# A change to a kernel

A Trainium2 kernel in Tile for eight cores. Each change is traced through the code before it is run; then its result is given, and at the end why.

## The inputs

From the reference program:

~~~python
kernel_name = 'mk_adj_resnorm_d1_adj_r2_11efc2'
_drawn_inputs = setup_float32
def setup_float32(seed: int=0):
    np.random.seed(seed)
    _w = jnp.asarray
    def _rec_inputs():
        import jax
        import jax.numpy as jnp
        _gk = jax.random.key(0)
        x = -0.0005207 + 1.001 * jax.random.normal(jax.random.fold_in(_gk, 1), (4096, 256), jnp.float32)
        _w = (1.0 + jnp.arange(4096, dtype=jnp.float32)) ** (-0.5)
        _w = _w / _w.mean()
        _pij = jnp.clip(0.00195312 * _w[:, None] * _w[None, :], 0.0, 1.0)
        _a = jax.random.uniform(jax.random.fold_in(_gk, 2), (4096, 4096)) < _pij
        _af = _a.astype(jnp.float32)
        adj = _af
        return (x, adj)
    x, adj = _rec_inputs()
    def _L0_gnn_setup():
        import jax, jax.numpy as jnp
        import numpy as np
        N = 2048
        INPUT_DIM = 256
        KEY_DIM = 64
        OUT_DIM = 256
        N_HEADS = 8
        def _xavier_normal(key, shape, gain):
            fan_in, fan_out = (shape[-2], shape[-1])
            std = gain * (2.0 / (fan_in + fan_out)) ** 0.5
            return jax.random.normal(key, shape, dtype=jnp.float32) * std
        key = jax.random.key(0)
        kx, ka, kk, kq, kv, ko = jax.random.split(key, 6)
        gain = 2.0 ** 0.5
        node_matrix = jax.random.normal(kx, (N, INPUT_DIM), dtype=jnp.float32)
        adjacency_matrix = jax.random.randint(ka, (N, N), 0, 2).astype(jnp.float32)
        Wks = _xavier_normal(kk, (N_HEADS, INPUT_DIM, KEY_DIM), gain)
        Wqs = _xavier_normal(kq, (N_HEADS, INPUT_DIM, KEY_DIM), gain)
        Wvs = _xavier_normal(kv, (N_HEADS, INPUT_DIM, KEY_DIM), gain)
        Wo = _xavier_normal(ko, (N_HEADS, KEY_DIM, OUT_DIM), gain)
        return {'node_matrix': node_matrix, 'adjacency_matrix': adjacency_matrix, 'Wks': Wks, 'Wqs': Wqs, 'Wvs': Wvs, 'Wo': Wo}
    _L0_gnn_all = _L0_gnn_setup()
    _L0_gnn_in = {k: v for k, v in _L0_gnn_all.items() if k in ('Wks', 'Wqs', 'Wvs', 'Wo')}
    del _L0_gnn_all
    return {'x': x, 'adj': adj, 'L0_gnn_Wks': _L0_gnn_in['Wks'], 'L0_gnn_Wqs': _L0_gnn_in['Wqs'], 'L0_gnn_Wvs': _L0_gnn_in['Wvs'], 'L0_gnn_Wo': _L0_gnn_in['Wo']}
def setup_float32(seed=0):
    import zlib
    import numpy as np
    out = dict(_drawn_inputs(seed))
    spreads = {}
    factors = {}
    for name, (base, spread) in spreads.items():
        noise = np.random.default_rng([zlib.crc32(name.encode()), seed]).standard_normal(out[name].shape)
        drawn = base * np.exp(spread * noise) if base else spread * noise
        out[name] = jnp.asarray(drawn.astype(out[name].dtype))
    for name, factor in factors.items():
        out[name] = (out[name] * factor).astype(out[name].dtype)
    return out
def setup_inputs():
    return {k: jnp.asarray(v).astype(jnp.bfloat16) for k, v in setup_float32(0).items()}
~~~

## The kernel

This version passes the check below.

~~~python
import concourse.bass as bass
from concourse import mybir
from concourse.masks import make_identity
dt = mybir.dt
ALU = mybir.AluOpType
ACTF = mybir.ActivationFunctionType
AX = mybir.AxisListType
BF, F32 = dt.bfloat16, dt.float32
BIG = 1.0e16
def input_shard_spec():
    return {}
def kernel(tc, ins, outs):
    nc = tc.nc
    x, adj = ins["x"], ins["adj"]
    wk, wq, wv, wo = (ins["L0_gnn_" + n] for n in ("Wks", "Wqs", "Wvs", "Wo"))
    out = outs[0]
    pid = nc.partition_id()
    adj_q = adj[:, :].rearrange("(k l p) m -> p l k m", k=16, p=8)
    x_q = x[:, :].rearrange("(k l p) d -> p l k d", k=16, p=8)
    with tc.sbuf_pool(name="per", bufs=1) as per:
        ident = per.tile([128, 128], BF, name="ident")
        make_identity(nc, ident[:])
        rep = per.tile([128, 8, 8, 16], BF, name="rep")
        A = per.tile([128, 4, 4096], BF, name="A")
        xq = per.tile([128, 4, 256], BF, name="xq")
        GT = per.tile([128, 2, 32, 8, 16], BF, name="GT")
        YT = per.tile([128, 2, 8, 512], BF, name="YT")
        wv_s = per.tile([128, 2, 8, 64], BF, name="wv_s")
        wo_s = per.tile([128, 4, 256], BF, name="wo_s")
        for t in range(4):
            for j in range(8):
                eng = (nc.sync, nc.scalar)[j % 2]
                eng.dma_start(out=xq[16 * j : 16 * j + 16, t, :], in_=x_q[bass.ds(pid, 1), t * 8 + j, :, :])
        for t in range(4):
            for j in range(8):
                eng = (nc.sync, nc.scalar)[j % 2]
                eng.dma_start(out=A[16 * j : 16 * j + 16, t, :], in_=adj_q[bass.ds(pid, 1), t * 8 + j, :, :])
        for c in range(2):
            nc.sync.dma_start(out=wv_s[:, c, :, :], in_=wv[:, c * 128 : (c + 1) * 128, :].rearrange("h d k -> d h k"))
        nc.scalar.dma_start(out=wo_s[:], in_=wo[:, :, :].rearrange("(a b) k o -> (b k) a o", b=2))
        for j in range(8):
            for h in range(8):
                nc.scalar.mul(rep[:, j, h, :], ident[:, 16 * j : 16 * j + 16], BIG)
        for t in range(4):
            for k in range(16):
                v = A[:, t, 256 * k : 256 * k + 256].rearrange("p (l s) -> p l s", s=8)[:, 8 * t : 8 * t + 8, bass.ds(pid, 1)]
                e = ident[:].rearrange("p (j k) -> p j k", k=16)[:, :, k : k + 1]
                nc.vector.tensor_tensor(out=v, in0=v, in1=e, op=ALU.max)
        with tc.sbuf_pool(name="pre", bufs=1) as pre, tc.psum_pool(name="prep", bufs=2) as pp:
            wq_s = pre.tile([128, 2, 8, 64], BF, name="wq_s")
            wk_s = pre.tile([128, 2, 8, 64], BF, name="wk_s")
            for c in range(2):
                nc.sync.dma_start(out=wq_s[:, c, :, :], in_=wq[:, c * 128 : (c + 1) * 128, :].rearrange("h d k -> d h k"))
                nc.scalar.dma_start(out=wk_s[:, c, :, :], in_=wk[:, c * 128 : (c + 1) * 128, :].rearrange("h d k -> d h k"))
            wkT = pre.tile([128, 4, 2, 128], BF, name="wkT")
            xqT = pre.tile([128, 2, 512], BF, name="xqT")
            QT = pre.tile([128, 4, 512], BF, name="QT")
            for c in range(2):
                pt = pp.tile([128, 4, 128], BF, name="pt")
                for t in range(4):
                    nc.tensor.transpose(pt[:, t, :], xq[:, t, c * 128 : (c + 1) * 128], ident[:])
                nc.vector.tensor_copy(out=xqT[:, c, :], in_=pt[:].rearrange("p a b -> p (a b)"))
            for c in range(2):
                pt = pp.tile([128, 4, 128], BF, name="pt")
                for a in range(4):
                    nc.tensor.transpose(pt[:, a, :], wk_s[:, c, 2 * a : 2 * a + 2, :].rearrange("p a b -> p (a b)"), ident[:])
                nc.vector.tensor_copy(out=wkT[:, :, c, :], in_=pt[:])
            for a in range(4):
                pq = pp.tile([128, 512], F32, name="pq")
                for c in range(2):
                    nc.tensor.matmul(pq[:], lhsT=wq_s[:, c, 2 * a : 2 * a + 2, :].rearrange("p a b -> p (a b)"), rhs=xqT[:, c, :], start=c == 0, stop=c == 1)
                nc.scalar.mul(QT[:, a, :], pq[:], 0.125)
            for h in range(8):
                o = 64 * (h % 2)
                for c in range(2):
                    pg = pp.tile([128, 512], F32, name="pg")
                    nc.tensor.matmul(pg[:], lhsT=wkT[o : o + 64, h // 2, c, :], rhs=QT[o : o + 64, h // 2, :], start=True, stop=True)
                    eng = nc.vector if c else nc.scalar
                    (nc.vector.tensor_copy if c else nc.scalar.copy)(GT[:, c, :, h, :], pg[:].rearrange("p (l k) -> p l k", k=16))
        dense(tc, x, A, GT, YT, rep, ident)
        with tc.sbuf_pool(name="post", bufs=1) as post, tc.psum_pool(name="postp", bufs=2) as pp:
            ZT = post.tile([128, 4, 512], BF, name="ZT")
            for a in range(4):
                pz = pp.tile([128, 512], F32, name="pz")
                for b in range(2):
                    for c in range(2):
                        nc.tensor.matmul(pz[64 * b : 64 * b + 64, :], lhsT=wv_s[:, c, 2 * a + b, :], rhs=YT[:, c, 2 * a + b, :], start=c == 0, stop=c == 1)
                nc.vector.tensor_copy(out=ZT[:, a, :], in_=pz[:])
            mhalf = post.tile([128, 1], F32, name="mhalf")
            nc.vector.memset(mhalf[:], -0.5)
            mine = post.tile([128, 4, 256], BF, name="mine")
            for t in range(4):
                po = pp.tile([128, 256], F32, name="po")
                for a in range(4):
                    nc.tensor.matmul(po[:], lhsT=ZT[:, a, t * 128 : (t + 1) * 128], rhs=wo_s[:, a, :], start=a == 0, stop=a == 3)
                r = post.tile([128, 256], F32, name="r", bufs=2)
                nc.vector.tensor_tensor(out=r[:], in0=po[:], in1=xq[:, t, :], op=ALU.add)
                st = post.tile([128, 6], F32, name="st", bufs=2)
                mv = post.tile([128, 2], F32, name="mv", bufs=2)
                nc.vector.bn_stats(out=st[:], in_=r[:])
                nc.vector.bn_aggr(out=mv[:], in_=st[:])
                rs = post.tile([128, 1], F32, name="rs", bufs=2)
                nc.gpsimd.tensor_scalar(rs[:], mv[:, 1:2], 1e-5, None, ALU.add)
                nc.gpsimd.tensor_tensor(out=rs[:], in0=rs[:], in1=mhalf[:], op=ALU.pow)
                nc.vector.tensor_scalar(mine[:, t, :], r[:], mv[:, 0:1], rs[:], ALU.subtract, ALU.mult)
            every = post.tile([128, 8, 1024], BF, name="every")
            with tc.collective(replica_groups=[list(range(8))], shared_outs=[every[:]], sems=1) as cc:
                (recv,) = cc.sems
                cc.remote_dma_broadcast_einops(every[:], mine[:].rearrange("p a b -> p (a b)"), remote_sem=recv, repeat="R p f -> S p R f")
                cc.wait_inc(recv, 16, acquire=[every[:]])
            o5 = out[:, :].rearrange("(k t j r) d -> j k r t d", k=16, t=4, j=8)
            for j in range(8):
                for r in range(8):
                    eng = (nc.sync, nc.scalar)[r % 2]
                    eng.dma_start(out=o5[j, :, r, :, :], in_=every[16 * j : 16 * j + 16, r, :].rearrange("p (t d) -> p t d", t=4))
def dense(tc, x, A, GT, YT, rep, ident):
    nc = tc.nc
    with tc.sbuf_pool(name="dn", bufs=1) as dn, tc.psum_pool(name="dnp", bufs=2) as pp:
        X = dn.tile([128, 32, 256], BF, name="X")
        XT = dn.tile([128, 2, 4096], BF, name="XT")
        nc.sync.dma_start(out=X[:], in_=x[:, :].rearrange("(c p) d -> p c d", p=128))
        nc.vector.tensor_scalar(A[:], A[:], -1.0, None, ALU.add)
        for half in range(2):
            for b in range(8):
                pt = pp.tile([128, 4, 128], BF, name="pt")
                for i in range(4):
                    nc.tensor.transpose(pt[:, i, :], X[:, 4 * b + i, half * 128 : half * 128 + 128], ident[:])
                nc.vector.tensor_copy(out=XT[:, half, 512 * b : 512 * b + 512], in_=pt[:].rearrange("p a b -> p (a b)"))
        S = dn.tile([128, 4096], F32, name="S")
        P = dn.tile([128, 4096], BF, name="P")
        PT = dn.tile([128, 32, 128], BF, name="PT")
        mx8 = dn.tile([128, 8], F32, name="mx8")
        nm = dn.tile([128, 1], F32, name="nm")
        sm = dn.tile([128, 1], F32, name="sm")
        rc = dn.tile([128, 1], F32, name="rc")
        for t in range(4):
            with tc.For_i(0, 8, 1) as j:
                for b in range(8):
                    ps = pp.tile([128, 512], F32, name="ps")
                    for c in range(2):
                        g = GT[:, c, 8 * t : 8 * t + 8, :, :].rearrange("p l h k -> p l (h k)")[:, bass.ds(j, 1), :].rearrange("p l f -> p (l f)")
                        nc.tensor.matmul(ps[:], lhsT=g, rhs=XT[:, c, 512 * b : 512 * b + 512], start=c == 0, stop=False)
                    rj = rep[:].rearrange("p l h k -> p l (h k)")[:, bass.ds(j, 1), :].rearrange("p l f -> p (l f)")
                    nc.tensor.matmul(ps[:], lhsT=rj, rhs=A[:, t, 512 * b : 512 * b + 512], start=False, stop=True)
                    nc.scalar.copy(S[:, 512 * b : 512 * b + 512], ps[:])
                    nc.vector.reduce_max(out=mx8[:, b : b + 1], in_=ps[:], axis=AX.X)
                nc.vector.tensor_reduce(out=nm[:], in_=mx8[:], axis=AX.X, op=ALU.max, negate=True)
                nc.scalar.activation(P[:], S[:], ACTF.Exp, bias=nm[:], accum_out=sm[:])
                nc.vector.reciprocal(rc[:], sm[:])
                nc.vector.tensor_scalar(P[:], P[:], rc[:], None, ALU.mult)
                for b in range(8):
                    pt = pp.tile([128, 4, 128], BF, name="pt")
                    for i in range(4):
                        nc.tensor.transpose(pt[:, i, :], P[:, (4 * b + i) * 128 : (4 * b + i + 1) * 128], ident[:])
                    nc.vector.tensor_copy(out=PT[:, 4 * b : 4 * b + 4, :], in_=pt[:])
                py = pp.tile([128, 2, 128], F32, name="py")
                for c in range(2):
                    for b in range(32):
                        nc.tensor.matmul(py[:, c, :], lhsT=X[:, b, c * 128 : c * 128 + 128], rhs=PT[:, b, :], start=b == 0, stop=b == 31)
                for c in range(2):
                    nc.vector.tensor_copy(
                        out=YT[:, c, :, 128 * t : 128 * t + 128].rearrange("p h (l k) -> p h l k", k=16)[:, :, bass.ds(j, 1), :],
                        in_=py[:, c, :].rearrange("p (h l k) -> p h l k", l=1, k=16),
                    )
~~~

## The check

Each version is built for the chip and then run in the instruction-level simulator with its race detector on. The run must end, and the outputs must be finite and agree with the reference within bounds. A version can fail by a data race, a semaphore race, a deadlock, NaN or inf, wrong values, a read of memory that it has not written, or a refusal by the build. The simulator fills memory that was never written with NaN and refuses most reads of bytes that still belong to an earlier tile. Tile gives a tile its slot at its first write; tiles of one tag take their slots in the order in which the code first writes them, while other ready work may be reordered; a deadlock over slots is found when the kernel is built. The race detector takes semaphore waits and drains, with what follows from them, as order. Queue order serves between TensorE's matmuls and transposes, except in the row-tile case below; on another engine it does not order a compute instruction's write after an earlier compute instruction's read, whatever the distance. It also counts as data races, when nothing orders them, two engines on one PSUM bank and 32-partition quadrant, reads included; two matmuls from different row tiles of one tiling mode into one bank and quadrant; and two Pool instructions in which different Q7 cores both read or both write the same 16 partitions, the cores being counted from each operand's start partition. A wait on an engine's compute instruction covers its earlier compute instructions. Most reads of SBUF or PSUM bytes last written under another tensor's name are refused, padding included.

## Change 1, to the kernel above

~~~diff
--- before.py
+++ after.py
@@ -1,164 +1,431 @@
+import ml_dtypes
+import numpy as np
 import concourse.bass as bass
 from concourse import mybir
-from concourse.masks import make_identity
 dt = mybir.dt
 ALU = mybir.AluOpType
 ACTF = mybir.ActivationFunctionType
 AX = mybir.AxisListType
-BF, F32 = dt.bfloat16, dt.float32
+BF, F32, I32, U32 = dt.bfloat16, dt.float32, dt.int32, dt.uint32
 BIG = 1.0e16
+BLOCKS = ((0, 512, 40), (512, 1024, 32), (1536, 1024, 24), (2560, 1024, 24), (3584, 512, 16))
+NCAND = sum(b[2] for b in BLOCKS)
+MAIN, SEG = 32, 72
 def input_shard_spec():
     return {}
+def groups_of_rows():
+    deg = np.minimum(256.0 / np.sqrt(1.0 + 8.0 * np.arange(512)), 256.0) + 1.0
+    tot, cnt = np.zeros(32), np.zeros(32, int)
+    g, k = np.zeros(512, int), np.zeros(512, int)
+    for n in range(512):
+        free = [l for l in range(32) if cnt[l] < 16]
+        l = min(free, key=lambda i: (tot[i] + (16 - cnt[i]) * 5.0, i))
+        g[n], k[n] = l, cnt[l]
+        tot[l] += deg[n]
+        cnt[l] += 1
+    return g, k
+def constants():
+    bf = ml_dtypes.bfloat16
+    g, k = groups_of_rows()
+    n = np.arange(512)
+    perm = np.zeros((128, 4, 512), np.float32)
+    perm[n % 128, n // 128, 16 * g + k] = 1
+    q = 16 * g + k
+    permT = np.zeros((128, 4, 512), np.float32)
+    permT[q % 128, q // 128, n] = 1
+    ind = np.zeros((128, 4, 32), np.float32)
+    ind[n % 128, n // 128, g] = 2.0**k
+    p = np.arange(128)
+    sel = np.zeros((128, 4, 2, 8, 16), np.float32)
+    for t in range(4):
+        for lq in range(8):
+            for kk in range(16):
+                sel[p % 32 == 8 * t + lq, t, kk // 8, lq, kk] = 1
+    msk = np.zeros((128, 4, 32), np.float32)
+    msk[p, p // 32, :] = 1
+    rep = np.zeros((128, 8, 8, 16), np.float32)
+    for h in range(8):
+        rep[p, p // 16, h, p % 16] = -BIG
+    ident = np.eye(128, dtype=np.float32)
+    bits = np.zeros((128, NCAND + 1), np.int32)
+    o = 0
+    for start, _, cap in BLOCKS:
+        bits[:, o : o + cap] = 0x40000000 | (start // 512) << 2
+        o += cap
+    bits[:, :NCAND] |= (p // 32)[:, None]
+    bits[:, NCAND] = 1 << (p % 8)
+    iota = np.broadcast_to(np.arange(256, dtype=np.float32), (128, 256))
+    first = np.concatenate([ind.reshape(128, -1), ident], 1).astype(bf)
+    rest = np.concatenate([a.reshape(128, -1) for a in (perm, sel, msk, rep, permT)], 1).astype(bf)
+    return first, rest, np.ascontiguousarray(bits), np.ascontiguousarray(iota)
 def kernel(tc, ins, outs):
     nc = tc.nc
     x, adj = ins["x"], ins["adj"]
     wk, wq, wv, wo = (ins["L0_gnn_" + n] for n in ("Wks", "Wqs", "Wvs", "Wo"))
     out = outs[0]
     pid = nc.partition_id()
-    adj_q = adj[:, :].rearrange("(k l p) m -> p l k m", k=16, p=8)
-    x_q = x[:, :].rearrange("(k l p) d -> p l k d", k=16, p=8)
+    c_first, c_rest, c_bits, c_iota = constants()
+    d_first = nc.inline_tensor(c_first, name="c_first")
+    d_rest = nc.inline_tensor(c_rest, name="c_rest")
+    d_bits = nc.inline_tensor(c_bits, name="c_bits")
+    d_iota = nc.inline_tensor(c_iota, name="c_iota")
+    adj_n = adj[:, :].rearrange("(u p r) m -> r p u m", u=4, r=8)
+    x_n = x[:, :].rearrange("(u p r) d -> r p u d", u=4, r=8)
     with tc.sbuf_pool(name="per", bufs=1) as per:
-        ident = per.tile([128, 128], BF, name="ident")
-        make_identity(nc, ident[:])
-        rep = per.tile([128, 8, 8, 16], BF, name="rep")
-        A = per.tile([128, 4, 4096], BF, name="A")
-        xq = per.tile([128, 4, 256], BF, name="xq")
-        GT = per.tile([128, 2, 32, 8, 16], BF, name="GT")
+        first = per.tile([128, 256], BF, name="first")
+        rest = per.tile([128, c_rest.shape[1]], BF, name="rest")
+        bits = per.tile([128, NCAND + 1], I32, name="bits")
+        iota = per.tile([128, 256], F32, name="iota")
+        A = [per.tile([128, 4, cols], BF, name=f"A{b}") for b, (_, cols, _) in enumerate(BLOCKS)]
+        xn = per.tile([128, 4, 256], BF, name="xn")
+        GT = per.tile([128, 2, 32, 128], BF, name="GT")
         YT = per.tile([128, 2, 8, 512], BF, name="YT")
+        wq_s = per.tile([128, 2, 8, 64], BF, name="wq_s")
+        wk_s = per.tile([128, 2, 8, 64], BF, name="wk_s")
         wv_s = per.tile([128, 2, 8, 64], BF, name="wv_s")
         wo_s = per.tile([128, 4, 256], BF, name="wo_s")
-        for t in range(4):
-            for j in range(8):
-                eng = (nc.sync, nc.scalar)[j % 2]
-                eng.dma_start(out=xq[16 * j : 16 * j + 16, t, :], in_=x_q[bass.ds(pid, 1), t * 8 + j, :, :])
-        for t in range(4):
-            for j in range(8):
-                eng = (nc.sync, nc.scalar)[j % 2]
-                eng.dma_start(out=A[16 * j : 16 * j + 16, t, :], in_=adj_q[bass.ds(pid, 1), t * 8 + j, :, :])
+        nc.scalar.dma_start(out=first[:], in_=d_first[:, :])
+        for b, (start, cols, _) in enumerate(BLOCKS):
+            nc.sync.dma_start(out=A[b][:], in_=adj_n[bass.ds(pid, 1), :, :, start : start + cols])
+            if b == 0:
+                nc.scalar.dma_start(out=iota[:], in_=d_iota[:, :])
+                nc.scalar.dma_start(out=bits[:], in_=d_bits[:, :])
+                nc.scalar.dma_start(out=xn[:], in_=x_n[bass.ds(pid, 1), :, :, :])
+                nc.scalar.dma_start(out=rest[:, 0:2048], in_=d_rest[:, 0:2048])
         for c in range(2):
-            nc.sync.dma_start(out=wv_s[:, c, :, :], in_=wv[:, c * 128 : (c + 1) * 128, :].rearrange("h d k -> d h k"))
+            nc.scalar.dma_start(out=wq_s[:, c, :, :], in_=wq[:, c * 128 : (c + 1) * 128, :].rearrange("h d k -> d h k"))
+            nc.scalar.dma_start(out=wk_s[:, c, :, :], in_=wk[:, c * 128 : (c + 1) * 128, :].rearrange("h d k -> d h k"))
+        nc.scalar.dma_start(out=rest[:, 2048:], in_=d_rest[:, 2048:])
+        for c in range(2):
+            nc.scalar.dma_start(out=wv_s[:, c, :, :], in_=wv[:, c * 128 : (c + 1) * 128, :].rearrange("h d k -> d h k"))
         nc.scalar.dma_start(out=wo_s[:], in_=wo[:, :, :].rearrange("(a b) k o -> (b k) a o", b=2))
-        for j in range(8):
-            for h in range(8):
-                nc.scalar.mul(rep[:, j, h, :], ident[:, 16 * j : 16 * j + 16], BIG)
-        for t in range(4):
-            for k in range(16):
-                v = A[:, t, 256 * k : 256 * k + 256].rearrange("p (l s) -> p l s", s=8)[:, 8 * t : 8 * t + 8, bass.ds(pid, 1)]
-                e = ident[:].rearrange("p (j k) -> p j k", k=16)[:, :, k : k + 1]
-                nc.vector.tensor_tensor(out=v, in0=v, in1=e, op=ALU.max)
-        with tc.sbuf_pool(name="pre", bufs=1) as pre, tc.psum_pool(name="prep", bufs=2) as pp:
-            wq_s = pre.tile([128, 2, 8, 64], BF, name="wq_s")
-            wk_s = pre.tile([128, 2, 8, 64], BF, name="wk_s")
-            for c in range(2):
-                nc.sync.dma_start(out=wq_s[:, c, :, :], in_=wq[:, c * 128 : (c + 1) * 128, :].rearrange("h d k -> d h k"))
-                nc.scalar.dma_start(out=wk_s[:, c, :, :], in_=wk[:, c * 128 : (c + 1) * 128, :].rearrange("h d k -> d h k"))
-            wkT = pre.tile([128, 4, 2, 128], BF, name="wkT")
-            xqT = pre.tile([128, 2, 512], BF, name="xqT")
-            QT = pre.tile([128, 4, 512], BF, name="QT")
-            for c in range(2):
-                pt = pp.tile([128, 4, 128], BF, name="pt")
-                for t in range(4):
-                    nc.tensor.transpose(pt[:, t, :], xq[:, t, c * 128 : (c + 1) * 128], ident[:])
-                nc.vector.tensor_copy(out=xqT[:, c, :], in_=pt[:].rearrange("p a b -> p (a b)"))
-            for c in range(2):
-                pt = pp.tile([128, 4, 128], BF, name="pt")
+        ind = first[:, 0:128].rearrange("p (u l) -> p u l", u=4)
+        ident = first[:, 128:256]
+        perm = rest[:, 0:2048].rearrange("p (u q) -> p u q", u=4)
+        sel = rest[:, 2048:3072].rearrange("p (t h f) -> p t h f", t=4, h=2)
+        msk = rest[:, 3072:3200].rearrange("p (s r) -> p s r", s=4)
+        rep = rest[:, 3200:4224].rearrange("p (l f) -> p l f", l=8)
+        permT = rest[:, 4224:6272].rearrange("p (t n) -> p t n", t=4)
+        ovf = per.tile([128, 8], F32, name="ovf")
+        idxM = per.tile([128, 4, 32], U32, name="idxM")
+        idxS = per.tile([128, 16], U32, name="idxS")
+        B4 = per.tile([128, 4, 192], BF, name="B4")
+        B0 = per.tile([128, 512], BF, name="B0")
+        with tc.sbuf_pool(name="fast", bufs=1) as fs, tc.psum_pool(name="fastp", bufs=2) as pp:
+            for b, (start, cols, _) in enumerate(BLOCKS):
+                for u in range(4):
+                    lo, hi = max(start, 1024 * u), min(start + cols, 1024 * u + 1024)
+                    if lo < hi:
+                        v = A[b][:, u, lo - start : hi - start].rearrange("p (n r) -> p n r", r=8)[:, :, bass.ds(pid, 1)]
+                        e = ident[:, (lo - 1024 * u) // 8 : (hi - 1024 * u) // 8].unsqueeze(2)
+                        nc.vector.tensor_tensor(out=v, in0=v, in1=e, op=ALU.max)
+            cand = fs.tile([128, NCAND], F32, name="cand")
+            o = 0
+            for b, (start, cols, cap) in enumerate(BLOCKS):
+                n = cols // 4
+                pw = pp.tile([128, 256], F32, name="pw", tag="a")
+                av = A[b][:].rearrange("p u (i s) -> p u i s", s=4)
+                for s in range(4):
+                    for u in range(4):
+                        nc.tensor.matmul(pw[32 * s : 32 * s + 32, 0:n], lhsT=ind[:, u, :], rhs=av[:, u, :, s], start=u == 0, stop=u == 3, tile_position=(0, 32 * s))
+                key = fs.tile([128, 256], F32, name="key", bufs=2)
+                nc.vector.scalar_tensor_tensor(key[:, 0:n], pw[:, 0:n], 256.0, iota[:, 0:n], ALU.mult, ALU.add)
+                for r in range(cap // 8):
+                    m8 = cand[:, o : o + 8]
+                    nc.vector.max(out=m8, in_=key[:, 0:n])
+                    if r < cap // 8 - 1:
+                        nc.vector.match_replace(out=key[:, 0:n], in_to_replace=m8, in_values=key[:, 0:n], imm_value=-1.0)
+                    o += 8
+                nc.vector.tensor_scalar(ovf[:, b : b + 1], cand[:, o - 1 : o], 256.0, None, ALU.is_ge)
+            ki = fs.tile([128, NCAND], I32, name="ki")
+            nc.vector.tensor_copy(out=ki[:], in_=cand[:])
+            k2 = fs.tile([128, NCAND], I32, name="k2")
+            nc.vector.scalar_tensor_tensor(k2[:], ki[:], 5, bits[:, 0:NCAND], ALU.logical_shift_left, ALU.bitwise_or)
+            srt = fs.tile([128, 128], I32, name="srt")
+            k2f, srtf = k2[:].bitcast(F32), srt[:].bitcast(F32)
+            for r in range(16):
+                nc.vector.max(out=srtf[:, 8 * r : 8 * r + 8], in_=k2f)
+                if r < 15:
+                    nc.vector.match_replace(out=k2f, in_to_replace=srtf[:, 8 * r : 8 * r + 8], in_values=k2f, imm_value=0.0)
+                if r == 3:
+                    nodes(nc, fs, srt[:, 0:32], 128, 32, "m", idxM[:, 0:1, :])
+                if r == 8:
+                    c3 = fs.tile([32, 4, 40], F32, name="c3")
+                    for s in range(4):
+                        nc.gpsimd.tensor_copy(out=c3[:, s, :], in_=srtf[32 * s : 32 * s + 32, 32:72])
+                    c3v = c3[:].rearrange("p s r -> p (s r)")
+                    sp = fs.tile([32, 64], I32, name="sp")
+                    spf = sp[:].bitcast(F32)
+                    for q in range(8):
+                        nc.vector.max(out=spf[:, 8 * q : 8 * q + 8], in_=c3v)
+                        if q < 7:
+                            nc.vector.match_replace(out=c3v, in_to_replace=spf[:, 8 * q : 8 * q + 8], in_values=c3v, imm_value=0.0)
+                    st = fs.tile([32, 2, 32], U32, name="st")
+                    nodes(nc, fs, sp[:], 32, 64, "s", st[:])
+                    stv = st[:].rearrange("p a (x y) -> p a x y", y=2)
+                    for par in range(2):
+                        for hi in range(2):
+                            d = 64 * par + 32 * hi
+                            nc.vector.tensor_copy(out=idxS[d : d + 32, :], in_=stv[:, hi, :, par])
+            nodes(nc, fs, srt[:, 32:128], 128, 96, "x", idxM[:, 1:4, :])
+            lim = float(np.array([0x40000000 | 1 << 13], np.int32).view(np.float32)[0])
+            nc.vector.tensor_scalar(ovf[:, 5:6], srtf[:, 127:128], lim, None, ALU.is_ge)
+            nc.vector.tensor_scalar(ovf[:, 6:7], srtf[:, SEG : SEG + 1], lim, None, ALU.is_ge)
+            nc.vector.memset(ovf[:, 7:8], 0.0)
+            nc.vector.tensor_scalar(ovf[0:32, 7:8], spf[:, 63:64], lim, None, ALU.is_ge)
+            for s in range(4):
+                nc.vector.memset(ovf[32 * s : 32 * s + 1, 6:8], 0.0)
+            ovr = fs.tile([128, 1], BF, name="ovr")
+            nc.vector.tensor_reduce(out=ovr[:], in_=ovf[:], axis=AX.X, op=ALU.max)
+            pov = pp.tile([1, 1], F32, name="pov", tag="c")
+            ones = fs.tile([128, 1], BF, name="ones")
+            nc.vector.memset(ones[:], 1.0)
+            nc.tensor.matmul(pov[:], lhsT=ovr[:], rhs=ones[:], start=True, stop=True)
+            ovi = per.tile([1, 1], I32, name="ovi")
+            nc.vector.tensor_copy(out=ovi[:], in_=pov[:])
+            wkT = fs.tile([128, 4, 2, 128], BF, name="wkT")
+            xqT = fs.tile([128, 2, 512], BF, name="xqT")
+            QT = fs.tile([128, 4, 512], BF, name="QT")
+            for c in range(2):
+                pt = pp.tile([128, 512], F32, name="pt", tag="b")
+                for u in range(4):
+                    nc.tensor.matmul(pt[:], lhsT=xn[:, u, c * 128 : (c + 1) * 128], rhs=perm[:, u, :], start=u == 0, stop=u == 3)
+                nc.scalar.copy(xqT[:, c, :], pt[:])
+            for c in range(2):
+                pt = pp.tile([128, 4, 128], BF, name="pt2", tag="b")
                 for a in range(4):
-                    nc.tensor.transpose(pt[:, a, :], wk_s[:, c, 2 * a : 2 * a + 2, :].rearrange("p a b -> p (a b)"), ident[:])
-                nc.vector.tensor_copy(out=wkT[:, :, c, :], in_=pt[:])
+                    nc.tensor.transpose(pt[:, a, :], wk_s[:, c, 2 * a : 2 * a + 2, :].rearrange("p a b -> p (a b)"), ident)
+                nc.scalar.copy(wkT[:, :, c, :], pt[:])
             for a in range(4):
-                pq = pp.tile([128, 512], F32, name="pq")
+                pq = pp.tile([128, 512], F32, name="pq", tag="b")
                 for c in range(2):
                     nc.tensor.matmul(pq[:], lhsT=wq_s[:, c, 2 * a : 2 * a + 2, :].rearrange("p a b -> p (a b)"), rhs=xqT[:, c, :], start=c == 0, stop=c == 1)
                 nc.scalar.mul(QT[:, a, :], pq[:], 0.125)
             for h in range(8):
-                o = 64 * (h % 2)
+                d = 64 * (h % 2)
                 for c in range(2):
-                    pg = pp.tile([128, 512], F32, name="pg")
-                    nc.tensor.matmul(pg[:], lhsT=wkT[o : o + 64, h // 2, c, :], rhs=QT[o : o + 64, h // 2, :], start=True, stop=True)
-                    eng = nc.vector if c else nc.scalar
-                    (nc.vector.tensor_copy if c else nc.scalar.copy)(GT[:, c, :, h, :], pg[:].rearrange("p (l k) -> p l k", k=16))
-        dense(tc, x, A, GT, YT, rep, ident)
+                    pg = pp.tile([128, 512], F32, name="pg", tag="b")
+                    nc.tensor.matmul(pg[:], lhsT=wkT[d : d + 64, h // 2, c, :], rhs=QT[d : d + 64, h // 2, :], start=True, stop=True)
+                    nc.scalar.copy(GT[:, c, :, 16 * h : 16 * h + 16], pg[:].rearrange("p (l k) -> p l k", k=16))
+            pb = pp.tile([128, 4, 128], F32, name="pb", tag="c")
+            spread(nc, fs, srt[:, 0:32], 128, 32, sel, msk, pb, "m")
+            unset(nc, fs, pb[:], bits[:, NCAND : NCAND + 1], B4[:, :, 0:128], [128, 4, 128], "m")
+            pb = pp.tile([128, 4, 64], F32, name="pb2", tag="c")
+            spread(nc, fs, sp[:], 32, 64, sel, None, pb, "s")
+            unset(nc, fs, pb[:], bits[:, NCAND : NCAND + 1], B4[:, :, 128:192], [128, 4, 64], "s")
+            nc.vector.tensor_copy(out=B0[:, 0:128], in_=B4[:, 0, 0:128])
+            pb = pp.tile([128, 3, 128], F32, name="pb3", tag="c")
+            for i in range(3):
+                spread(nc, fs, srt[:, 32 + 32 * i : 64 + 32 * i], 128, 32, sel, msk, pb[:, i : i + 1, :], "m", ts=(0,))
+            unset(nc, fs, pb[:], bits[:, NCAND : NCAND + 1], B0[:, 128:512].rearrange("p (a b) -> p a b", a=3), [128, 3, 128], "x")
+            def gather(idx, name, bufs):
+                t = fs.tile([128, 256], BF, name=name, bufs=bufs)
+                nc.gpsimd.indirect_dma_start(out=t[:], out_offset=None, in_=x[:, :], in_offset=bass.IndirectOffsetOnAxis(ap=idx, axis=0))
+                return t
+            for pr in range(16):
+                gs = [2 * pr, 2 * pr + 1] if pr else [1]
+                xm = {l: gather(idxM[:, 0, l : l + 1], f"xm{l % 2}", 3) for l in gs}
+                xs = gather(idxS[:, pr : pr + 1], "xs", 3)
+                pt = pp.tile([128, 2, 3, 128], BF, name="ptx", tag="a")
+                for c in range(2):
+                    for l in gs:
+                        nc.tensor.transpose(pt[:, c, l % 2, :], xm[l][:, c * 128 : c * 128 + 128], ident)
+                    nc.tensor.transpose(pt[:, c, 2, :], xs[:, c * 128 : c * 128 + 128], ident)
+                g0 = gs[0] % 2
+                XT = fs.tile([128, 2, 2, 192], BF, name="XT", bufs=2)
+                nc.scalar.copy(XT[:, :, g0:2, 0:128], pt[:, :, g0:2, :])
+                nc.scalar.copy(XT[:, :, :, 128:192], pt[:, :, 2, :].rearrange("p c (g r) -> p c g r", g=2))
+                ps = pp.tile([128, 2, 192], F32, name="ps", tag="b")
+                for l in gs:
+                    for c in range(2):
+                        nc.tensor.matmul(ps[:, l % 2, :], lhsT=GT[:, c, l, :], rhs=XT[:, c, l % 2, :], start=c == 0, stop=False)
+                    nc.tensor.matmul(ps[:, l % 2, :], lhsT=rep[:, l % 8, :], rhs=B4[:, l // 8, :], start=False, stop=True)
+                nm = fs.tile([128, 2], F32, name="nm", bufs=2)
+                nc.vector.tensor_reduce(out=nm[:, g0:2], in_=ps[:, g0:2, :], axis=AX.X, op=ALU.max, negate=True)
+                P = fs.tile([128, 2, 192], BF, name="P", bufs=2)
+                sm = fs.tile([128, 2], F32, name="sm", bufs=2)
+                for l in gs:
+                    i = l % 2
+                    nc.scalar.activation(P[:, i, :], ps[:, i, :], ACTF.Exp, bias=nm[:, i : i + 1], accum_out=sm[:, i : i + 1])
+                nc.vector.reciprocal(sm[:, g0:2], sm[:, g0:2])
+                for l in gs:
+                    i = l % 2
+                    nc.vector.tensor_scalar(P[:, i, :], P[:, i, :], sm[:, i : i + 1], None, ALU.mult)
+                pt = pp.tile([128, 3, 128], BF, name="ptp", tag="c")
+                PT = fs.tile([128, 3, 128], BF, name="PT", bufs=2)
+                for l in gs:
+                    i = l % 2
+                    nc.tensor.transpose(pt[:, i, :], P[:, i, 0:128], ident)
+                    nc.tensor.transpose(pt[64 * i : 64 * i + 64, 2, :], P[:, i, 128:192], ident)
+                if g0 == 0:
+                    nc.vector.tensor_copy(out=PT[:], in_=pt[:])
+                else:
+                    nc.vector.tensor_copy(out=PT[:, 1, :], in_=pt[:, 1, :])
+                    nc.vector.tensor_copy(out=PT[64:128, 2, :], in_=pt[64:128, 2, :])
+                py = pp.tile([128, 2, 2, 128], F32, name="py", tag="d")
+                for l in gs:
+                    i = l % 2
+                    for c in range(2):
+                        nc.tensor.matmul(py[:, c, i, :], lhsT=xm[l][:, c * 128 : c * 128 + 128], rhs=PT[:, i, :], start=True, stop=False)
+                        nc.tensor.matmul(py[:, c, i, :], lhsT=xs[64 * i : 64 * i + 64, c * 128 : c * 128 + 128], rhs=PT[64 * i : 64 * i + 64, 2, :], start=False, stop=True)
+                for c in range(2):
+                    dst = YT[:, c, :, 32 * pr + 16 * g0 : 32 * pr + 32].rearrange("p h (g k) -> p h g k", k=16)
+                    src = py[:, c, g0:2, :].rearrange("p g (h k) -> p h g k", k=16)
+                    (nc.vector.tensor_copy if c else nc.scalar.copy)(dst, src)
+            xg = [gather(idxM[:, i, 0:1], f"xg{i}", 1) for i in range(4)]
+            XT = fs.tile([128, 2, 512], BF, name="XT0")
+            for c in range(2):
+                pt = pp.tile([128, 512], BF, name="ptx", tag="a")
+                for i in range(4):
+                    nc.tensor.transpose(pt[:, 128 * i : 128 * i + 128], xg[i][:, c * 128 : c * 128 + 128], ident)
+                nc.scalar.copy(XT[:, c, :], pt[:])
+            ps = pp.tile([128, 512], F32, name="ps0", tag="b")
+            for c in range(2):
+                nc.tensor.matmul(ps[:], lhsT=GT[:, c, 0, :], rhs=XT[:, c, :], start=c == 0, stop=False)
+            nc.tensor.matmul(ps[:], lhsT=rep[:, 0, :], rhs=B0[:], start=False, stop=True)
+            nm = fs.tile([128, 1], F32, name="nm0")
+            sm = fs.tile([128, 1], F32, name="sm0")
+            P = fs.tile([128, 512], BF, name="P0")
+            nc.vector.tensor_reduce(out=nm[:], in_=ps[:], axis=AX.X, op=ALU.max, negate=True)
+            nc.scalar.activation(P[:], ps[:], ACTF.Exp, bias=nm[:], accum_out=sm[:])
+            nc.vector.reciprocal(sm[:], sm[:])
+            nc.vector.tensor_scalar(P[:], P[:], sm[:], None, ALU.mult)
+            pt = pp.tile([128, 4, 128], BF, name="ptp0", tag="c")
+            for i in range(4):
+                nc.tensor.transpose(pt[:, i, :], P[:, 128 * i : 128 * i + 128], ident)
+            PT = fs.tile([128, 4, 128], BF, name="PT0")
+            nc.vector.tensor_copy(out=PT[:], in_=pt[:])
+            py = pp.tile([128, 2, 128], F32, name="py0", tag="d")
+            for c in range(2):
+                for i in range(4):
+                    nc.tensor.matmul(py[:, c, :], lhsT=xg[i][:, c * 128 : c * 128 + 128], rhs=PT[:, i, :], start=i == 0, stop=i == 3)
+            for c in range(2):
+                nc.vector.tensor_copy(out=YT[:, c, :, 0:16], in_=py[:, c, :].rearrange("p (h k) -> p h k", k=16))
+        full = nc.values_load(ovi[0:1, 0:1], min_val=0, max_val=128)
+        with tc.If(full > 0):
+            dense(tc, x, A, GT, YT, perm, ident)
         with tc.sbuf_pool(name="post", bufs=1) as post, tc.psum_pool(name="postp", bufs=2) as pp:
+            mhalf = post.tile([128, 1], F32, name="mhalf")
+            nc.vector.memset(mhalf[:], -0.5)
             ZT = post.tile([128, 4, 512], BF, name="ZT")
             for a in range(4):
                 pz = pp.tile([128, 512], F32, name="pz")
                 for b in range(2):
                     for c in range(2):
                         nc.tensor.matmul(pz[64 * b : 64 * b + 64, :], lhsT=wv_s[:, c, 2 * a + b, :], rhs=YT[:, c, 2 * a + b, :], start=c == 0, stop=c == 1)
-                nc.vector.tensor_copy(out=ZT[:, a, :], in_=pz[:])
-            mhalf = post.tile([128, 1], F32, name="mhalf")
-            nc.vector.memset(mhalf[:], -0.5)
-            mine = post.tile([128, 4, 256], BF, name="mine")
+                (nc.vector.tensor_copy if a % 2 else nc.scalar.copy)(ZT[:, a, :], pz[:])
+            og = post.tile([128, 4, 256], BF, name="og")
             for t in range(4):
                 po = pp.tile([128, 256], F32, name="po")
                 for a in range(4):
                     nc.tensor.matmul(po[:], lhsT=ZT[:, a, t * 128 : (t + 1) * 128], rhs=wo_s[:, a, :], start=a == 0, stop=a == 3)
-                r = post.tile([128, 256], F32, name="r", bufs=2)
-                nc.vector.tensor_tensor(out=r[:], in0=po[:], in1=xq[:, t, :], op=ALU.add)
+                (nc.vector.tensor_copy if t % 2 else nc.scalar.copy)(og[:, t, :], po[:])
+            mine = post.tile([128, 4, 256], BF, name="mine")
+            mv = post.tile([128, 4, 2], F32, name="mv")
+            rs = post.tile([128, 4], F32, name="rs")
+            r = post.tile([128, 4, 256], F32, name="r")
+            for u in range(4):
+                po = pp.tile([128, 256], F32, name="po")
+                for t in range(4):
+                    nc.tensor.matmul(po[:], lhsT=permT[:, t, u * 128 : u * 128 + 128], rhs=og[:, t, :], start=t == 0, stop=t == 3)
+                nc.vector.tensor_tensor(out=r[:, u, :], in0=po[:], in1=xn[:, u, :], op=ALU.add)
                 st = post.tile([128, 6], F32, name="st", bufs=2)
-                mv = post.tile([128, 2], F32, name="mv", bufs=2)
-                nc.vector.bn_stats(out=st[:], in_=r[:])
-                nc.vector.bn_aggr(out=mv[:], in_=st[:])
-                rs = post.tile([128, 1], F32, name="rs", bufs=2)
-                nc.gpsimd.tensor_scalar(rs[:], mv[:, 1:2], 1e-5, None, ALU.add)
-                nc.gpsimd.tensor_tensor(out=rs[:], in0=rs[:], in1=mhalf[:], op=ALU.pow)
-                nc.vector.tensor_scalar(mine[:, t, :], r[:], mv[:, 0:1], rs[:], ALU.subtract, ALU.mult)
+                nc.vector.bn_stats(out=st[:], in_=r[:, u, :])
+                nc.vector.bn_aggr(out=mv[:, u, :], in_=st[:])
+            nc.gpsimd.tensor_scalar(rs[:], mv[:, :, 1], 1e-5, None, ALU.add)
+            nc.gpsimd.tensor_tensor(out=rs[:], in0=rs[:], in1=mhalf[:].to_broadcast([128, 4]), op=ALU.pow)
+            for u in range(4):
+                nc.vector.tensor_scalar(mine[:, u, :], r[:, u, :], mv[:, u, 0:1], rs[:, u : u + 1], ALU.subtract, ALU.mult)
             every = post.tile([128, 8, 1024], BF, name="every")
             with tc.collective(replica_groups=[list(range(8))], shared_outs=[every[:]], sems=1) as cc:
                 (recv,) = cc.sems
                 cc.remote_dma_broadcast_einops(every[:], mine[:].rearrange("p a b -> p (a b)"), remote_sem=recv, repeat="R p f -> S p R f")
                 cc.wait_inc(recv, 16, acquire=[every[:]])
-            o5 = out[:, :].rearrange("(k t j r) d -> j k r t d", k=16, t=4, j=8)
-            for j in range(8):
-                for r in range(8):
-                    eng = (nc.sync, nc.scalar)[r % 2]
-                    eng.dma_start(out=o5[j, :, r, :, :], in_=every[16 * j : 16 * j + 16, r, :].rearrange("p (t d) -> p t d", t=4))
-def dense(tc, x, A, GT, YT, rep, ident):
+            ov = out[:, :].rearrange("(u p r) d -> u p r d", u=4, r=8)
+            for u in range(4):
+                (nc.sync if u % 2 else nc.scalar).dma_start(out=ov[u], in_=every[:, :, 256 * u : 256 * u + 256])
+def nodes(nc, pool, keys, p, n, tag, dst):
+    t1 = pool.tile([p, n], I32, name="t1" + tag)
+    t2 = pool.tile([p, n], I32, name="t2" + tag)
+    t3 = pool.tile([p, n], I32, name="t3" + tag)
+    nc.vector.tensor_scalar(t1[:], keys, 0x1C, 7, ALU.bitwise_and, ALU.logical_shift_left)
+    nc.vector.tensor_scalar(t2[:], keys, 0x1FE0, 3, ALU.bitwise_and, ALU.logical_shift_right)
+    nc.vector.scalar_tensor_tensor(t3[:], keys, 3, t2[:], ALU.bitwise_and, ALU.bitwise_or)
+    nc.vector.tensor_tensor(out=t1[:], in0=t1[:], in1=t3[:], op=ALU.add)
+    nc.vector.transpose(out=dst.rearrange("p a l -> p (a l)"), in_=t1[:].bitcast(U32))
+def spread(nc, pool, keys, p, n, sel, msk, dst, tag, ts=(0, 1, 2, 3)):
+    wb = pool.tile([p, 2, n], I32, name="wb" + tag, bufs=2)
+    nc.vector.tensor_scalar(wb[:, 0, :], keys, 13, 255, ALU.logical_shift_right, ALU.bitwise_and)
+    nc.vector.tensor_scalar(wb[:, 1, :], keys, 21, 255, ALU.logical_shift_right, ALU.bitwise_and)
+    if msk is None:
+        w = pool.tile([p, 2, n], BF, name="w" + tag)
+        nc.vector.tensor_copy(out=w[:], in_=wb[:])
+    else:
+        w = pool.tile([p, 2, 4 * n], BF, name="w" + tag, bufs=2)
+        for i in range(2):
+            nc.vector.tensor_tensor(
+                out=w[:, i, :].rearrange("p (s r) -> p s r", s=4),
+                in0=wb[:, i, :].unsqueeze(1).to_broadcast([p, 4, n]),
+                in1=msk,
+                op=ALU.mult,
+            )
+    for j, t in enumerate(ts):
+        for i in range(2):
+            nc.tensor.matmul(dst[:, j, :], lhsT=sel[0:p, t, i, :], rhs=w[:, i, :], start=i == 0, stop=i == 1)
+def unset(nc, pool, src, bit, dst, shape, tag):
+    a = pool.tile(shape, I32, name="ua" + tag)
+    nc.vector.tensor_copy(out=a[:], in_=src)
+    nc.vector.tensor_scalar(a[:], a[:], bit, None, ALU.bitwise_and)
+    nc.vector.tensor_scalar(dst, a[:], 0.0, None, ALU.is_equal)
+def dense(tc, x, A, GT, YT, perm, ident):
     nc = tc.nc
     with tc.sbuf_pool(name="dn", bufs=1) as dn, tc.psum_pool(name="dnp", bufs=2) as pp:
         X = dn.tile([128, 32, 256], BF, name="X")
-        XT = dn.tile([128, 2, 4096], BF, name="XT")
+        XT = dn.tile([128, 2, 4096], BF, name="dXT")
         nc.sync.dma_start(out=X[:], in_=x[:, :].rearrange("(c p) d -> p c d", p=128))
-        nc.vector.tensor_scalar(A[:], A[:], -1.0, None, ALU.add)
+        for a in A:
+            nc.vector.tensor_scalar(a[:], a[:], -1.0, None, ALU.add)
         for half in range(2):
             for b in range(8):
-                pt = pp.tile([128, 4, 128], BF, name="pt")
+                pt = pp.tile([128, 4, 128], BF, name="dpt")
                 for i in range(4):
-                    nc.tensor.transpose(pt[:, i, :], X[:, 4 * b + i, half * 128 : half * 128 + 128], ident[:])
+                    nc.tensor.transpose(pt[:, i, :], X[:, 4 * b + i, half * 128 : half * 128 + 128], ident)
                 nc.vector.tensor_copy(out=XT[:, half, 512 * b : 512 * b + 512], in_=pt[:].rearrange("p a b -> p (a b)"))
-        S = dn.tile([128, 4096], F32, name="S")
-        P = dn.tile([128, 4096], BF, name="P")
-        PT = dn.tile([128, 32, 128], BF, name="PT")
+        S = dn.tile([128, 4096], F32, name="dS")
+        P = dn.tile([128, 4096], BF, name="dP")
+        PT = dn.tile([128, 32, 128], BF, name="dPT")
+        R = dn.tile([128, 4, 8, 16], BF, name="dR")
         mx8 = dn.tile([128, 8], F32, name="mx8")
-        nm = dn.tile([128, 1], F32, name="nm")
-        sm = dn.tile([128, 1], F32, name="sm")
-        rc = dn.tile([128, 1], F32, name="rc")
-        for t in range(4):
-            with tc.For_i(0, 8, 1) as j:
-                for b in range(8):
-                    ps = pp.tile([128, 512], F32, name="ps")
-                    for c in range(2):
-                        g = GT[:, c, 8 * t : 8 * t + 8, :, :].rearrange("p l h k -> p l (h k)")[:, bass.ds(j, 1), :].rearrange("p l f -> p (l f)")
-                        nc.tensor.matmul(ps[:], lhsT=g, rhs=XT[:, c, 512 * b : 512 * b + 512], start=c == 0, stop=False)
-                    rj = rep[:].rearrange("p l h k -> p l (h k)")[:, bass.ds(j, 1), :].rearrange("p l f -> p (l f)")
-                    nc.tensor.matmul(ps[:], lhsT=rj, rhs=A[:, t, 512 * b : 512 * b + 512], start=False, stop=True)
-                    nc.scalar.copy(S[:, 512 * b : 512 * b + 512], ps[:])
-                    nc.vector.reduce_max(out=mx8[:, b : b + 1], in_=ps[:], axis=AX.X)
-                nc.vector.tensor_reduce(out=nm[:], in_=mx8[:], axis=AX.X, op=ALU.max, negate=True)
-                nc.scalar.activation(P[:], S[:], ACTF.Exp, bias=nm[:], accum_out=sm[:])
-                nc.vector.reciprocal(rc[:], sm[:])
-                nc.vector.tensor_scalar(P[:], P[:], rc[:], None, ALU.mult)
-                for b in range(8):
-                    pt = pp.tile([128, 4, 128], BF, name="pt")
-                    for i in range(4):
-                        nc.tensor.transpose(pt[:, i, :], P[:, (4 * b + i) * 128 : (4 * b + i + 1) * 128], ident[:])
-                    nc.vector.tensor_copy(out=PT[:, 4 * b : 4 * b + 4, :], in_=pt[:])
-                py = pp.tile([128, 2, 128], F32, name="py")
+        nm = dn.tile([128, 1], F32, name="dnm")
+        sm = dn.tile([128, 1], F32, name="dsm")
+        with tc.For_i(0, 32, 1) as l:
+            sl = perm.rearrange("p u (l k) -> p u l k", k=16)[:, :, bass.ds(l, 1), :]
+            for u in range(4):
+                nc.vector.tensor_scalar(R[:, u, :, :], sl[:, u, :, :].to_broadcast([128, 8, 16]), BIG, None, ALU.mult)
+            for b in range(8):
+                a, o = next((A[i], 512 * b - s) for i, (s, w, _) in enumerate(BLOCKS) if s <= 512 * b < s + w)
+                ps = pp.tile([128, 512], F32, name="dps")
                 for c in range(2):
-                    for b in range(32):
-                        nc.tensor.matmul(py[:, c, :], lhsT=X[:, b, c * 128 : c * 128 + 128], rhs=PT[:, b, :], start=b == 0, stop=b == 31)
-                for c in range(2):
-                    nc.vector.tensor_copy(
-                        out=YT[:, c, :, 128 * t : 128 * t + 128].rearrange("p h (l k) -> p h l k", k=16)[:, :, bass.ds(j, 1), :],
-                        in_=py[:, c, :].rearrange("p (h l k) -> p h l k", l=1, k=16),
-                    )
+                    nc.tensor.matmul(ps[:], lhsT=GT[:, c, bass.ds(l, 1), :].rearrange("p a f -> p (a f)"), rhs=XT[:, c, 512 * b : 512 * b + 512], start=c == 0, stop=False)
+                for u in range(4):
+                    nc.tensor.matmul(ps[:], lhsT=R[:, u, :, :].rearrange("p h k -> p (h k)"), rhs=a[:, u, o : o + 512], start=False, stop=u == 3)
+                nc.scalar.copy(S[:, 512 * b : 512 * b + 512], ps[:])
+                nc.vector.reduce_max(out=mx8[:, b : b + 1], in_=ps[:], axis=AX.X)
+            nc.vector.tensor_reduce(out=nm[:], in_=mx8[:], axis=AX.X, op=ALU.max, negate=True)
+            nc.scalar.activation(P[:], S[:], ACTF.Exp, bias=nm[:], accum_out=sm[:])
+            nc.vector.reciprocal(sm[:], sm[:])
+            nc.vector.tensor_scalar(P[:], P[:], sm[:], None, ALU.mult)
+            for b in range(8):
+                pt = pp.tile([128, 4, 128], BF, name="dpt")
+                for i in range(4):
+                    nc.tensor.transpose(pt[:, i, :], P[:, (4 * b + i) * 128 : (4 * b + i + 1) * 128], ident)
+                nc.vector.tensor_copy(out=PT[:, 4 * b : 4 * b + 4, :], in_=pt[:])
+            py = pp.tile([128, 2, 128], F32, name="dpy")
+            for c in range(2):
+                for b in range(32):
+                    nc.tensor.matmul(py[:, c, :], lhsT=X[:, b, c * 128 : c * 128 + 128], rhs=PT[:, b, :], start=b == 0, stop=b == 31)
+            for c in range(2):
+                nc.vector.tensor_copy(
+                    out=YT[:, c, :, :].rearrange("p h (l k) -> p h l k", k=16)[:, :, bass.ds(l, 1), :],
+                    in_=py[:, c, :].rearrange("p (h l k) -> p h l k", l=1, k=16),
+                )
~~~

### Trace

1. Hunks in the diff's order.
   - Header: `BLOCKS`, `NCAND` = 40+32+24+24+16 = 136, `groups_of_rows`, `constants`, and four inline DRAM tensors.
   - Loads: rows become n = 128u+p, global row 8n+pid. `A` becomes five tiles, and `ident` and `rep` come from constants.
   - Fast pool: candidate selection, `nodes`, spill lists, `ovf`, Q/K products, `spread`/`unset`, 16 gather trips, and group 0 alone. PSUM tags a, b, c, d with 2 slots each.
   - `tc.If(full > 0)` around a rewritten `dense`.
   - Tail: `og`, `permT`, batched `rs`, and four output DMAs.

2. Constant offsets. `perm` 2048, `sel` 4·2·8·16 = 1024 to 3072, `msk` 128 to 3200, `rep` 1024 to 4224, `permT` 2048 to 6272. The slices agree. The two loads into `rest` meet at 2048 and leave no gap. In `first`, 128+128 = 256.

3. Diagonal. Row n has self column 1024u+8p+pid. For block 1, u=0 covers 512..1024 and takes `ident[:, 64:128]`; u=1 covers 1024..1536 and takes `ident[:, 0:64]`. Each u is fully covered over the blocks: block 2 gives u=1 upper and u=2 lower, and so on. Every row gets its self edge, so no softmax row is wholly masked.

4. Keys. `ind` is 2^k, k ≤ 15, exact in bf16. The fp32 sum is at most 65535, and `65535*256+255` = 2^24−1 is exact. The four column tiles at `tile_position=(0, 32 * s)` write separate quadrants, each opening with u=0. The column index i makes keys unique, so `match_replace` removes exactly eight. 40 ≤ 128 and 32 ≤ 256, so -1 is never picked.

5. Packing. `ki << 5` is below 2^29. Bits 0-1 hold s, 2-4 hold block 0,1,3,5,7, 5-12 hold i, 13-28 hold the weight, and bit 30 is set. No word exceeds 0x5FFFFFFF, a finite float, so sorting by float keeps integer order. The Trainium skill's VectorE operands page says logical operations pass raw bits, so the shift and or are exact.

6. `nodes`. `(keys & 0x1C) << 7` is block·512, `(keys & 0x1FE0) >> 3` is 4i, plus s: the column itself, below 4096. The 32x32 transpose gives idxM[32s+r, a, l] from list (s, l). At r == 3 columns 0..31 of `srt` exist; at r == 8 columns 0..71 exist, and c3 reads 32..71. Nothing is read early.

7. The Pool copies to `c3`: do different Q7 cores touch one group? Copy s reads from start 32s and writes from 0, so core 0 reads 32s..32s+15 and always writes 0..15. Among the four there is no clash. The later `rs` operation reads partitions 32..47 with core 2, but it waits on VectorE, which has already waited on c3 in `nc.vector.max(..., in_=c3v)`. Ordered.

8. Spill map. idxS[64par+32hi+r, pr] is rank 32hi+r of group 2pr+par. `XT` splits `(g r)` by 64, and B4 columns 128..191 are spill ranks. They match. Main columns are 32s+r in both `w` and the gather.

9. `spread`/`unset`. Row 16lq+kk receives byte kk//8 of group 8t+lq; the mask keeps one s per column. `1 << (p % 8)` picks bit kk%8. Unconnected gives 1, and `rep` is -BIG at p = 16(l%8)+kk, output 16h+kk, the same order as `GT`. Bytes up to 255 are exact in bf16. The start on slice t+1 clears bits of a slice already finished in queue order.

10. Overflow. `ovf` columns 0..4 are set per block, 5 by rank 127, 6 by rank 72, 7 by memset then spill rank 63. All 128x8 elements are written. Group 0 is exempt from 6 and 7, and it does have 512 slots. `ovr` is a bf16 maximum of 0/1 values, not a sum; the Trainium skill does not say whether a builder check objects to that. A positive count selects `dense`, which recomputes all of YT, so a missed cap costs only time.

11. PSUM. Tags a..d at two banks make 8. `py` is 2·2·128·4 = 2048 bytes, `ps` 1536, `ptx` 1536, `pb` 2048. All fit in a bank. The `py` copies use ScalarE and VectorE on one bank; Tile's same-bank tracking within a tensor orders two engines.

12. Row tiles in `py`: can the two K=64 products race? For i=0 they use rows 0..63, for i=1 rows 64..127, same bank and quadrants. Issue order is full(c0), low(c0), full(c1), low(c1), full(c0,i=1), high, full, high. Between any low and any high stands a K=128 matmul that needs all row groups. Low and full share rows 0..63; full and high share rows 64..127. Order therefore follows through the full matmul, and the TensorE page of the Trainium skill says matmuls complete in program order. This is the sharpest point; it closes if the detector takes that chain. Accumulation is sound as well, since each (c, i) pair finishes before the next start.

13. Trip by hand. pr=0 has gs=[1], g0=1: `pt[:, :, 1:2]` and index 2 are written and read; `XT` main 0 is unwritten and unread; PT copies only index 1 and partitions 64..127. `YT` columns 16..31 are written. pr=1 writes 32..63, pr=15 writes 480..511, and group 0 writes 0..15. YT is complete.

14. Slots. xm0, xm1 and xs have 3 buffers and are used within one trip, XT and PT 2. No trip needs more than one of each tag, and tag writes follow code order, so no cycle is seen.

15. Dense and tail. R is `perm` slice times BIG over 8 heads, and A−1 summed over u gives 0 or −BIG. `next(...)` maps b=0 to block 0, b=1..2 to block 1, b=7 to block 4. `permT` returns og to rows n; `ov[u]` as [p, r, d] matches `every[:, R, 256u:]`. One more bf16 rounding is small.

16. Space. The persistent pool is about 92 KB; dense adds about 67 KB after the fast pool closes. Far below the limit.

17. Weighing. No certain fault was found. What remains is the row-tile pair in `py`, closed by the K=128 matmul `lhsT=xm[l][...]` between them, and builder acceptance of the integer scalar forms and the bf16 maximum. The riskiest new access is the indirect gather through `idxM`, closed by the 4096 bound in step 6. The forecast is a pass.

Verdict before the run: it passes the check (chance of passing: 70 in 100).

### Result

The version failed with a data race.

~~~text
concourse.bass_interp.WorkerRaceCondition: Worker process crashed during simulation: 1 (exit code 1), 2 (exit code 1), 3 (exit code 1), 4 (exit code 1), 5 (exit code 1), 6 (exit code 1), 7 (exit code 1), 8 (exit code 1)
Worker 1 raised bass_rust.PsumBankConflict: PSUM bank conflict (core 0): PE WRITE(py_632) and the earlier PE WRITE(py_632) both use PSUM bank 7, partitions 0-31, and nothing orders them: the earlier instruction is PE instruction #378 and engine PE is only synchronized with PE instructions through #370. PSUM collision: two Tensor Engine matmuls from different row tiles (stationary operands at SBUF partitions 0 and 64, tiling mode 64x128) write the same PSUM bank quadrant (partitions 0-127 and 0-127) without ordering. The PE array runs different row tiles of one tiling mode concurrently; on trn2 [cut]
Prior Instruction I-636 :  PE Matmult out=[dt.float32@py_632_set+256:[[512, 128], [1, 128]]] in=[dt.bfloat16@PT_626_set+256:[[384, 64], [1, 128]], dt.bfloat16@xs_595_set+128:[[256, 64], [1, 128]]] start_tensor_calc=False stop_tensor_calc=True tile_size=(64, 128) tile_position=(0, 0) ldweights=False  layer=timed_kernel
Current Instruction I-638 :  PE Matmult out=[dt.float32@py_632_set+128:[[512, 128], [1, 128]]] in=[dt.bfloat16@PT_626_set+24832:[[384, 64], [1, 128]], dt.bfloat16@xs_595_set+16384:[[256, 64], [1, 128]]] start_tensor_calc=False stop_tensor_calc=True tile_size=(64, 128) tile_position=(64, 0) ldweights=False  layer=timed_kernel
Prior Instruction Traceback:
File "kernel.py", line 270, in kernel
nc.tensor.matmul(py[:, c, i, :], lhsT=xs[64 * i : 64 * i + 64, c * 128 : c * 128 + 128], rhs=PT[64 * i : 64 * i + 64, 2, :], start=False, stop=True)
F
~~~

## Trying a fix

Step 12 names the pair but closes it wrongly. Both writes come from the `xs[64 * i : ...]` matmul. I-636 writes `py_632` at offset 256, so c=1, i=0, position (0, 0). I-638 writes at offset 128, so c=0, i=1, position (64, 0). Both use bank 7. The K=128 matmul between them was not taken as order: the message has PE synchronized only through #370, while the prior is #378. It is cut after "on trn2" and in the traceback. The change set this off with `py = pp.tile([128, 2, 2, 128], ...)`, one bank for both parities. A repair can separate the row tiles by bank or by a wait. One `py` per group does both, because a slot is reused only after its copies. `pg` also alternates row tiles, but its slots are already evacuated between them.

~~~diff
--- before.py
+++ after.py
@@ -263,14 +263,14 @@
                     nc.vector.tensor_copy(out=PT[:, 1, :], in_=pt[:, 1, :])
                     nc.vector.tensor_copy(out=PT[64:128, 2, :], in_=pt[64:128, 2, :])
-                py = pp.tile([128, 2, 2, 128], F32, name="py", tag="d")
                 for l in gs:
                     i = l % 2
+                    py = pp.tile([128, 2, 128], F32, name="py", tag="d")
                     for c in range(2):
-                        nc.tensor.matmul(py[:, c, i, :], lhsT=xm[l][:, c * 128 : c * 128 + 128], rhs=PT[:, i, :], start=True, stop=False)
-                        nc.tensor.matmul(py[:, c, i, :], lhsT=xs[64 * i : 64 * i + 64, c * 128 : c * 128 + 128], rhs=PT[64 * i : 64 * i + 64, 2, :], start=False, stop=True)
-                for c in range(2):
-                    dst = YT[:, c, :, 32 * pr + 16 * g0 : 32 * pr + 32].rearrange("p h (g k) -> p h g k", k=16)
-                    src = py[:, c, g0:2, :].rearrange("p g (h k) -> p h g k", k=16)
-                    (nc.vector.tensor_copy if c else nc.scalar.copy)(dst, src)
+                        nc.tensor.matmul(py[:, c, :], lhsT=xm[l][:, c * 128 : c * 128 + 128], rhs=PT[:, i, :], start=True, stop=False)
+                        nc.tensor.matmul(py[:, c, :], lhsT=xs[64 * i : 64 * i + 64, c * 128 : c * 128 + 128], rhs=PT[64 * i : 64 * i + 64, 2, :], start=False, stop=True)
+                    for c in range(2):
+                        dst = YT[:, c, :, 16 * l : 16 * l + 16]
+                        src = py[:, c, :].rearrange("p (h k) -> p h k", k=16)
+                        (nc.vector.tensor_copy if c else nc.scalar.copy)(dst, src)
             xg = [gather(idxM[:, i, 0:1], f"xg{i}", 1) for i in range(4)]
             XT = fs.tile([128, 2, 512], BF, name="XT0")
~~~

Each `py` now sees one row tile beside the K=128 products, and a slot passes to another parity only after both its copies, which themselves waited for its matmuls. Tag d keeps two slots, so PSUM stays at eight banks. Each group is copied before its slot is needed again, so no cycle arises. Columns 16l to 16l+15 match the old destinations. The remaining risk is a hidden fault in the later group 0 code, the If or the tail. Chance of passing: 83 in 100.

The patched version passed the check.

The run confirms that the row-tile conflict is gone and that no second fault stood behind it; the patched version was not run on a chip. The patch cures the fault: products of the two parities now reach one bank only across the wait for the copies. It gives up part of the double buffering. Two groups of a trip fill both slots of tag d, so the next trip waits for a copy sooner.

## Why change 1 failed

The check's own rule decides the case: queue order serves between TensorE's matmuls and transposes, "except in the row-tile case below", and two row tiles of one tiling mode may not write one bank and quadrant unordered. The K=128 matmul queued between them was not taken as order.

Before the change every product into `py` contracted over all 128 rows of `X` and `PT`, so no row tile reached that bank. The only 64-row products, those into `pg`, change row tile on a slot that has been copied out.

The PSUM page reports a chip error, measured for two row tiles of one mode writing one bank and quadrant. Here a full-array matmul stood between them and only the simulator was run, so this run does not show whether a chip would collide.

The trace in hindsight. Step 12 went wrong. It found the right pair, wrote the issue order correctly ("full(c1), low(c1), full(c0,i=1), high") and then closed it with "Order therefore follows through the full matmul". That composition was assumed. No sentence of the check lets a third matmul, itself ordered only by the queue, carry order between two row tiles.

The cited TensorE statement, that matmuls complete in program order, does not keep their writes apart: the same page gives starts about 4 ns apart for concurrent tiles. The slices `xs[64 * i : 64 * i + 64, ...]`, the single `py` tile of one bank, whose size step 11 counted rightly, and the absence of any wait between the `l` trips showed the fault before the run. The patched version changes just that: one `py` for each `l`.

Step 17 repeated the closure and then named the gather as the riskiest access, although step 12 had called `py` the sharpest point.

To carry over. When a change splits a contraction over partitions, check that products from different row tiles of one tiling mode, here those starting at partitions 0 and 64, never write one PSUM bank and quadrant without a wait or an explicit drain that orders them; a full-array matmul queued in between did not count as order here.
